# A change to a kernel

A Trainium2 kernel in raw Bass. Each change is traced through the code before it is run; then its result is given, and at the end why.

## The inputs

From the reference program:

~~~python
kernel_name = 'mk_xattn_ffn_d1_seqx_r8_21a750'
~~~

The reference program's inputs, by name, type and shape:

~~~text
x: float32 [16, 128, 256]
ctx_2048: float32 [16, 128, 256]
L0_xattn_Wq: float32 [256, 256]
L0_xattn_Wk: float32 [64, 256]
L0_xattn_Wv: float32 [64, 256]
L0_xattn_Wfc: float32 [256, 256]
L0_xattn_bfc: float32 [256]
L0_ffn_w_router: float32 [256, 16]
L0_ffn_we1: float32 [16, 256, 128]
L0_ffn_we3: float32 [16, 256, 128]
L0_ffn_we2: float32 [16, 128, 256]
L0_ffn_ws1: float32 [256, 512]
L0_ffn_ws3: float32 [256, 512]
L0_ffn_ws2: float32 [512, 256]
~~~

## The kernel

This version passes the check below. Parts that the changes do not touch are left out, as marked.

~~~python
import concourse.bass as bass
from concourse import mybir
from contextlib import ExitStack
P = 128
D = 256
KC = D // P
NB = 16
S = 128
T = NB * S
HD = 8
GROUPS, GH = 8, 4
HEADS = GROUPS * GH
QUADS = 4
HALVES = GROUPS // QUADS
PARTS = 3
GROUP_ROWS = QUADS * HD
ROWS = PARTS * GROUP_ROWS
SCALE = 1.0 / HD ** 0.5
EPS = 1e-5
CH = 512
NC = T // CH
CT = CH // P
E = 16
TOP = 4
SHARED = 4
UNITS = SHARED + E
WU = 3 * D
EARLY = 6
QCOLS = HALVES * GH * S
STACKS = 4
PAIRS = GROUPS // 2
PR = PAIRS
QR = 2
VW = 32
GR = 3
SR = 4
LATE = 3
def build(nc, x, ctxT, WqT, WkT, WvT, WfcT, bfc, wr, W, out):
    f32, f32r, f16, bf16 = mybir.dt.float32, mybir.dt.float32r, mybir.dt.float16, mybir.dt.bfloat16
    ALU, ACT, AX = mybir.AluOpType, mybir.ActivationFunctionType, mybir.AxisListType.X
    q_dram = nc.dram_tensor("q_scratch", [ROWS, HALVES * GH, T], f32, kind="Internal").ap()
    cw_dram = nc.dram_tensor("share_scratch", [E, T], f32, kind="Internal").ap()
    x_t = x.rearrange("(b p) d -> p b d", p=P)
    out_t = out.rearrange("(b p) d -> p b d", p=P)
    ctx_t = ctxT.rearrange("(k p) t -> p k t", p=P)
    def weight_view(w):
        return w.rearrange("(k p) n -> p k n", p=P)
    with ExitStack() as ctx:
        def sb(name, shape, dt, where=ctx):
            return where.enter_context(nc.sbuf_tensor(name, shape, dt))
        def sem(name):
            return ctx.enter_context(nc.semaphore(name))
# ... lines 53 to 55 left out
        mv = sb("mv", [P, NB, 2], f32)
        rstd = sb("rstd", [P, NB], f32)
        var = sb("var", [P, NB], f32)
        root = sb("root", [P, NB], f32)
        warm = sb("warm", [P, 1], f32)
        shift = sb("shift", [P, NB], f32)
        newton = sb("newton", [P, NB], f32)
        wr_raw = sb("wr_raw", [P, KC, E], f32)
        wr_cut = sb("wr_cut", [P, KC, 2, E], f32r)
        pair = sb("pair", [2 * E, E], f32)
        raw = [sb(f"raw{i}", [P, WU], f32) for i in range(2)]
        Wu = [sb(f"W{u}", [P, 2, WU], f32r) for u in range(EARLY)]
        att = ExitStack()
        with att:
            wq = sb("wq", [P, KC, D], f32, att)
            wk = sb("wk", [P, KC, HALVES * ROWS], f32, att)
            wv = sb("wv", [P, KC, GROUPS * HD], f32, att)
            wfc = sb("wfc", [P, KC, D], f32, att)
            bias = sb("bias", [P, D], f32, att)
            cT = sb("cT", [P, KC, T], f32, att)
            xn = sb("xn", [P, CT, D], f32, att)
            xT = sb("xT", [P, KC, CH], f32, att)
            qhl = [sb(f"qhl{c}", [P, HALVES, 2, CH], f32r, att) for c in range(QR)]
            kst = sb("kst", [P, HALVES, T], f32r, att)
            minus_hi = sb("minus_hi", [P, 1], f32, att)
            in_part = sb("in_part", [P, PARTS, QUADS], f32, att)
            own = sb("own", [P, QUADS], f32, att)
            vres = sb("vres", [P, CT, GROUPS, HD], f32, att)
            V3 = sb("V3", [P, NB, GROUPS, VW], bf16, att)
            qs = [sb(f"qs{i}", [P, QCOLS], f32r, att) for i in range(STACKS)]
            ks = [sb(f"ks{i}", [P, QUADS, HALVES, S], f32r, att) for i in range(STACKS)]
            p32 = [sb(f"p32_{i}", [P, 2 * GH * S], f32, att) for i in range(PR)]
            phi = [sb(f"phi_{i}", [P, 2 * GH * S], f16, att) for i in range(PR)]
            plo = [sb(f"plo_{i}", [P, 2 * GH * S], f16, att) for i in range(PR)]
            mx = [sb(f"mx{i}", [P, QUADS, HALVES, GH], f32, att) for i in range(STACKS)]
            mrow = [sb(f"mrow{i}", [HEADS, P], f32r, att) for i in range(STACKS)]
            rden = sb("rden", [P, HEADS // 2], f32, att)
            osum = sb("osum", [P, HEADS // 2, HD], f32, att)
            O = sb("O", [P, D], f32, att)
            OT = sb("OT", [P, KC, P], f32, att)
        ex = ExitStack()
        with ex:
            Wu += [sb(f"W{u}", [P, 2, WU], f32r, ex) for u in range(EARLY, UNITS - LATE)]
            x2hi = sb("x2hi", [P, KC, T], f32r, ex)
            x2lo = sb("x2lo", [P, KC, T], f32r, ex)
            cwT = sb("cwT", [E, T], f32, ex)
            shares = [sb(f"shares{i}", [P, CH], f32, ex) for i in range(SR)]
            h = [sb(f"h{i}", [P, CH], f32, ex) for i in range(2)]
            ghi = [sb(f"ghi{i}", [P, CH], f32r, ex) for i in range(GR)]
            glo = [sb(f"glo{i}", [P, CH], f32r, ex) for i in range(GR)]
            router = ExitStack()
            with router:
                xn2 = [sb(f"xn2_{i}", [P, CT, D], f32, router) for i in range(2)]
                lg = sb("lg", [P, NB, E], f32, router)
                pr = sb("pr", [P, NB, E], f32, router)
                above = sb("above", [P, NB, E], f32, router)
                tie = sb("tie", [P, NB, E], f32, router)
                rank = [sb("rank", [P, NB, E], f32, router), lg]
                top8 = sb("top8", [P, NB, 8], f32, router)
                cw = sb("cw", [P, NB, E], f32, router)
                one = sb("one", [P, NB, 1], f32, router)
            Wu += [sb(f"W{u}", [P, 2, WU], f32r, ex) for u in range(UNITS - LATE, UNITS)]
        logitsT = [xn2[c // 2][0:2 * E, 2 * (c % 2):2 * (c % 2) + 2, :].rearrange("p t d -> p (t d)") for c in range(NC)]
        ysb = [raw[m][:, 0:CH] for m in range(KC)]
        def banks(shapes):
            with ExitStack() as here:
                return [here.enter_context(nc.psum_tensor(name, shape, f32)) for name, shape in shapes]
        psQ0, psQ1, psT, psK, psV = banks([("psQ0", [P, CH]), ("psQ1", [P, CH]), ("psT", [P, KC, CH]),
                                           ("psK", [ROWS, CH]), ("psV", [P, 2 * CT, GROUPS * HD])])
        psQ = [psQ0, psQ1]
        psST0, psST1, psO, psM, psS0, psS1 = banks([
            ("psST0", [P, 2 * GH * S]), ("psST1", [P, 2 * GH * S]), ("psO", [P, HEADS // 2, VW]), ("psM", [P, 2 * D]),
            ("psS0", [P, GH * S]), ("psS1", [P, GH * S])])
        psS, psST = [psS0, psS1], [psST0, psST1]
        psH0, psH1, psG0, psG1, psC0, psC1, psY0, psY1 = banks([
            (name, [P, CH]) for name in ("psH0", "psH1", "psG0", "psG1", "psC0", "psC1", "psY0", "psY1")])
        psH, psG, psC, psY = [psH0, psH1], [psG0, psG1], [psC0, psC1], [psY0, psY1]
        x2_banks = [psC, psY]
        x_in = [sem(f"x_in{c}") for c in range(NC)]
        ctx_in = [sem(f"ctx_in{c}") for c in range(NC)]
        wq_in, wk_in, wv_in, wfc_in, bias_in, wr_in = (sem(n) for n in (
            "wq_in", "wk_in", "wv_in", "wfc_in", "bias_in", "wr_in"))
        raw_in = [sem(f"raw_in{i}") for i in range(2)]
        ident_zero, ident_made, fill_made = sem("ident_zero"), sem("ident_made"), sem("fill_made")
        ks_zero, ks_ready, ks_made = sem("ks_zero"), sem("ks_ready"), sem("ks_made")
        ks_other_made, own_made = sem("ks_other_made"), sem("own_made")
        part_ones, part_made = sem("part_ones"), sem("part_made")
        dve_steps = sem("dve_steps")
        warm_made, var_made, root_made = sem("warm_made"), sem("var_made"), sem("root_made")
        rstd_made = sem("rstd_made")
        xn_made, xT_psum, xT_made = sem("xn_made"), sem("xT_psum"), sem("xT_made")
        k_psum, v_psum, q_psum = sem("k_psum"), sem("v_psum"), sem("q_psum")
# ... lines 148 to 156 left out
        oT_psum, oT_made, fc_done, x1_made = sem("oT_psum"), sem("oT_made"), sem("fc_done"), sem("x1_made")
        w_hi, w_lo, wr_made = sem("w_hi"), sem("w_lo"), sem("wr_made")
        x2_psum, x2_hi_made, x2_lo_made = sem("x2_psum"), sem("x2_hi_made"), sem("x2_lo_made")
        logitsT_psum, logitsT_made = sem("logitsT_psum"), sem("logitsT_made")
# ... lines 161 to 164 left out
        up_done, gate_done, silu_done, prod_done = sem("up_done"), sem("gate_done"), sem("silu_done"), sem("prod_done")
# ... lines 166 to 168 left out
            def __init__(self, eng, s):
                self.eng, self.s, self.n = eng, s, 0
            def link(self, ins):
                ins.then_inc(self.s, 1)
                self.n = self.n + 1
                self.eng.wait_ge(self.s, self.n)
        def known(v):
            return isinstance(v, int)
        def wait(eng, s, v):
            if not known(v) or v > 0:
                eng.wait_ge(s, v)
        def batches(eng, body, peeled=1):
            for b in range(peeled):
                body(b, b % STACKS, b // STACKS)
            with eng.Fori(0, (NB - STACKS) // STACKS) as i:
                for u in range(peeled, STACKS + peeled):
                    body(STACKS * i + u, u % STACKS, i + u // STACKS)
            for b in range(NB - STACKS + peeled, NB):
                body(b, b % STACKS, b // STACKS)
        CUTS = ((0, 1), (2, 3), (4, 5), ())
        Q_PART, K_PART = (0, 1, 0), (0, 0, 1)
        def first(b):
            return known(b) and b == 0
        def last(b):
            return known(b) and b == NB - 1
        def slot_after(slot, turn, by):
            return (slot + by) % STACKS, turn + (slot + by) // STACKS
        def exists(b):
            return not known(b) or 0 <= b < NB
        STACKED = 16 * PARTS * HALVES
        def g_slot_used(n, u):
            return n - (GR - 1) if u >= GR else n - (UNITS % GR) + 1 if u < UNITS % GR else n - (UNITS % GR) - GR + 1
        block = ctx.enter_context(nc.Block())
        @block.sync
        def _(sp):
            for c in range(NC):
                cs, bs = slice(c * CH, (c + 1) * CH), slice(c * CT, (c + 1) * CT)
                sp.dma_start(cT[:, :, cs], ctx_t[:, :, cs]).then_inc(ctx_in[c], 16)
                sp.dma_start(xres[:, bs, :], x_t[:, bs, :]).then_inc(x_in[c], 16)
            sp.dma_start(bias[:], bfc.partition_broadcast(P)).then_inc(bias_in, 16)
            sp.dma_start(wfc[:], weight_view(WfcT)).then_inc(wfc_in, 16)
            sp.dma_start(wr_raw[:], weight_view(wr)).then_inc(wr_in, 16)
            def load_stack(b, slot):
                sp.dma_start(qs[slot][0:ROWS, :].bitcast(f32).rearrange("p (g t) -> p g t", t=S),
                             q_dram.rearrange("p g (b t) -> p g b t", t=S)[:, :, bass.ds(b, 1), :]
                             .rearrange("p g b t -> p g (b t)")).then_inc(stack_in[slot], 16)
            def store(c, part):
                for half in range(HALVES):
                    sp.dma_start(q_dram[part * GROUP_ROWS:(part + 1) * GROUP_ROWS, half * GH:(half + 1) * GH,
                                        c * CH:(c + 1) * CH].rearrange("r j t -> j r t"),
                                 qhl[c % QR][:, half, Q_PART[part], :].bitcast(f32)).then_inc(stacked[c], 16)
            def load_row(b, slot):
                sp.wait_ge(row_made, b + 1)
                sp.dma_start(qs[slot][ROWS:ROWS + QUADS, :].bitcast(f32), mrow[slot][:].bitcast(f32))\
                  .then_inc(row_in[slot], 16)
            for c in range(NC):
                if c == NC - 1:
                    sp.wait_ge(fill_made, STACKS)
                    load_row(0, 0)
                sp.wait_ge(q_hi_made, HALVES * (c + 1))
                for part in (0, 2):
                    store(c, part)
                sp.wait_ge(q_lo_made, HALVES * (c + 1))
                store(c, 1)
                if c == 0:
                    sp.wait_ge(stacked[0], STACKED)
                    for b in range(STACKS):
                        load_stack(b, b)
            def sp_batch(b, slot, turn):
                if not first(b):
                    load_row(b, slot)
                if first(b):
                    for c in range(1, NC):
                        sp.wait_ge(stacked[c], STACKED)
                elif exists(b + STACKS - 1):
                    sp.wait_ge(st_psum, PAIRS * b)
                    load_stack(b + STACKS - 1, (slot + STACKS - 1) % STACKS)
            batches(sp, sp_batch)
            def store_out(c):
                bs = bass.ds(c * CT, CT)
                sp.wait_ge(final, 2 * (c + 1))
                sp.dma_start(out_t[:, bs, :], xres[:, bs, :]).then_inc(stored, 16)
            def load_shares(c, es):
                for e in es:
                    wait(sp, prod_done, UNITS * c + SHARED + e + 1 - (SR if e >= SR else SR + SHARED))
                    sp.dma_start(shares[e % SR][:], cw_dram[e, :][bass.ds(c * CH, CH)].partition_broadcast(P))\
                      .then_inc(share_in[e % SR], 16)
            for c in range(NC):
                cs = slice(c * CH, (c + 1) * CH)
                sp.wait_ge(cwT_made, c + 1)
                sp.dma_start(cw_dram[:, cs], cwT[:, cs]).then_inc(cw_stored[c], 16)
                if c == 0:
                    sp.wait_ge(cw_stored[0], 16)
                    load_shares(0, range(SR))
            load_shares(0, range(SR, E))
            for c in range(1, NC):
                sp.wait_ge(cw_stored[c], 16)
            with sp.Fori(1, NC) as c:
                load_shares(c, range(SR))
                store_out(c - 1)
                load_shares(c, range(SR, E))
            store_out(NC - 1)
            sp.wait_ge(stored, 16 * NC)
        @block.scalar
        def _(act):
            act.dma_start(wk[:], weight_view(WkT)).then_inc(wk_in, 16)
            act.dma_start(wv[:], weight_view(WvT)).then_inc(wv_in, 16)
            act.dma_start(wq[:], weight_view(WqT)).then_inc(wq_in, 16)
            def roots(c, bs):
                act.wait_ge(var_made, c + 1)
                act.activation(root[:, bs], var[:, bs], ACT.Sqrt).then_inc(root_made, 1)
            act.wait_ge(warm_made, 1)
            act.activation(warm[:], warm[:], ACT.Sqrt)
            def high_k(c, half):
                act.wait_ge(k_psum, HALVES * c + half + 1)
                act.activation(kst[0:ROWS, half, c * CH:(c + 1) * CH], psK[:], ACT.Copy).then_inc(k_hi_made, 1)
            def norm_x(c):
                act.wait_ge(rstd_made, c + 1)
                wait(act, xT_psum, c)
                for t in range(CT):
                    b = c * CT + t
                    act.activation(xn[:, t, :], xres[:, b, :], ACT.Identity, bias=shift[:, b:b + 1],
                                   scale=rstd[:, b:b + 1]).then_inc(xn_made, 1)
            def high_w(u):
                act.wait_ge(raw_in[u % 2], 16 * (u // 2 + 1))
                act.activation(Wu[u][:, 0, :], raw[u % 2][:], ACT.Copy).then_inc(w_hi, 1)
            def block_keys(b, slot):
                for quad in range(QUADS - 1, QUADS):
                    ins = act.activation(ks[slot][0:ROWS, quad, :, :], kst[0:ROWS, :, bass.ds(b * S, S)].bitcast(f32),
                                         ACT.Copy, scale=own[0:ROWS, quad:quad + 1])
                ins.then_inc(ks_other_made, 1)
            roots(0, slice(0, CT))
            for c in range(NC):
# ... lines 302 to 305 left out
                wait(act, q_psum, 2 * c)
                act.activation(xT[:], psT[:], ACT.Copy).then_inc(xT_made, 1)
                if c + 1 < NC:
                    roots(c + 1, slice((c + 1) * CT, (c + 2) * CT))
# ... lines 310 to 312 left out
                for half in range(HALVES):
                    act.wait_ge(q_psum, 2 * c + half + 1)
                    if half == 0 and c >= QR:
                        act.wait_ge(stacked[c - QR], STACKED)
                    act.activation(qhl[c % QR][:, half, 0, :], psQ[half][:], ACT.Copy).then_inc(q_hi_made, 1)
                for u in CUTS[c]:
                    high_w(u)
                if c == 0:
                    act.wait_ge(own_made, 1)
                    act.wait_ge(k_lo_made, HALVES)
                if c < 2:
                    block_keys(c, c)
            act.wait_ge(k_lo_made, HALVES * NC)
            def act_oT(b):
                act.wait_ge(oT_psum, b + 1)
                act.activation(OT[:].rearrange("p k t -> p (k t)"), psM[:, 0:D], ACT.Copy).then_inc(oT_made, 1)
            def act_batch(b, slot, turn):
                for p in range(PAIRS):
                    n, r = PAIRS * b + p, p
                    if p == 1 and exists(b + 2):
                        block_keys(b + 2, (slot + 2) % STACKS)
                    act.wait_ge(st_psum, n + 1)
                    wait(act, pv_done, n - PR + 1)
                    act.activation(phi[r][:], psST[p % 2][:], ACT.Exp, scale=SCALE).then_inc(phi_made, 1)
                    wait(act, plo_made, n - PR + 1)
                    act.activation(p32[r][:], psST[p % 2][:], ACT.Exp, scale=SCALE).then_inc(p32_made, 1)
                    if p == 3 and exists(b - 1):
                        act_oT(b - 1)
            batches(act, act_batch, peeled=2)
            act_oT(NB - 1)
            roots(NC, slice(0, NB))
            def high_x2(c):
                act.wait_ge(x2_psum, c + 1)
                for k in range(KC):
                    act.activation(x2hi[:, k, c * CH:(c + 1) * CH], x2_banks[c % 2][k][:], ACT.Copy)\
                       .then_inc(x2_hi_made, 1)
            def silu(n, u):
                act.wait_ge(up_done, n + 1)
                wait(act, glo_made, n - 1)
                act.activation(h[u % 2][:], psH[u % 2][:], ACT.Silu).then_inc(silu_done, 1)
            def high_g(n, u):
                act.wait_ge(prod_done, n + 1)
                wait(act, down_done, g_slot_used(n, u))
                act.activation(ghi[u % GR][:], h[u % 2][:], ACT.Copy).then_inc(ghi_made, 1)
            high_x2(0)
            high_x2(1)
            silu(0, 0)
            high_x2(2)
            high_g(0, 0)
            high_x2(3)
            silu(1, 1)
            high_g(1, 1)
            for c in range(NC):
                act.wait_ge(logitsT_psum, c + 1)
                act.activation(logitsT[c], psC[c % 2][0:2 * E, :], ACT.Copy)\
                   .then_inc(logitsT_made, 1)
            act.wait_ge(shifted, 1)
            act.activation(pr[:], lg[:], ACT.Exp).then_inc(exps, 1)
            for u in range(2, SHARED):
                silu(u, u)
                high_g(u, u)
            for c in range(NC):
                act.wait_ge(cwT_psum, c + 1)
                act.activation(cwT[:, c * CH:(c + 1) * CH], psC[c % 2][0:E, :], ACT.Copy).then_inc(cwT_made, 1)
            def act_y(c):
                act.wait_ge(down_done, UNITS * (c + 1))
                for m in range(KC):
                    act.activation(ysb[m], psY[m][:], ACT.Copy).then_inc(y_made, 1)
            def act_chunk(c):
                for u in range(SHARED if first(c) else 0, UNITS):
                    silu(UNITS * c + u, u)
                    high_g(UNITS * c + u, u)
                    if u == 1:
                        act_y(c - 1)
# ... lines 387 to 391 left out
        def _(pool):
# ... lines 393 to 396 left out
            def load_raw(u):
                wait(pool, w_lo, u - 1)
                pool.dma_start(raw[u % 2][:], W[u]).then_inc(raw_in[u % 2], 16)
            def cut_lo(u):
                pool.wait_ge(w_hi, u + 1)
                pool.tensor_tensor(Wu[u][:, 1, :], raw[u % 2][:], Wu[u][:, 0, :].bitcast(f32), ALU.subtract)\
                    .then_inc(w_lo, 1)
                if u + 2 < UNITS:
                    load_raw(u + 2)
# ... lines 406 to 415 left out
            for slot in range(STACKS):
# ... lines 417 to 421 left out
                pool.affine_select(out=rows, in_=rows.bitcast(f32), compare_op=ALU.not_equal, fill=-1.0, base=0,
                                   pattern=[[-1, QUADS], [0, HALVES * S]], channel_multiplier=1).then_inc(ks_ready, 1)
                pool.wait_ge(ks_ready, slot + 1)
            pool.wait_ge(bias_in, 16)
# ... lines 426 to 432 left out
            def pool_batch(b, slot, turn):
                for p in range(PAIRS):
                    n, r = PAIRS * b + p, p
                    pool.wait_ge(p32_made, n + 1)
                    wait(pool, pv_done, n - PR + 1)
                    pool.tensor_tensor(plo[r][:], p32[r][:], phi[r][:], ALU.subtract).then_inc(plo_made, 1)
            batches(pool, pool_batch)
            pool.wait_ge(x1_made, NB)
            for u in range(EARLY, UNITS):
                cut_lo(u)
        @block.vector
        def _(dve):
            steps = Steps(dve, dve_steps)
            def variances(bs):
                for b in range(bs.start, bs.stop):
                    ins = dve.bn_aggr(mv[:, b, :], stats[:, b, :])
                steps.link(ins)
                dve.tensor_scalar(var[:, bs], mv[:, bs, 1], EPS, None, ALU.add).then_inc(var_made, 1)
            def make_rstd(times, bs):
                dve.wait_ge(root_made, times)
                steps.link(dve.reciprocal(rstd[:, bs], root[:, bs]))
                steps.link(dve.tensor_tensor(newton[:, bs], rstd[:, bs], rstd[:, bs], ALU.mult))
                steps.link(dve.tensor_tensor(newton[:, bs], newton[:, bs], var[:, bs], ALU.mult))
                steps.link(dve.tensor_scalar(newton[:, bs], newton[:, bs], -0.5, 1.5, ALU.mult, ALU.add))
                steps.link(dve.tensor_tensor(rstd[:, bs], rstd[:, bs], newton[:, bs], ALU.mult))
                dve.scalar_tensor_tensor(shift[:, bs], mv[:, bs, 0], -1.0, rstd[:, bs], ALU.mult, ALU.mult)\
                   .then_inc(rstd_made, 1)
            def cut_hi(u):
                dve.wait_ge(raw_in[u % 2], 16 * (u // 2 + 1))
                dve.tensor_copy(Wu[u][:, 0, :], raw[u % 2][:]).then_inc(w_hi, 1)
            def normed(to, b):
                return dve.tensor_scalar(to, xres[:, b, :], mv[:, b, 0:1], rstd[:, b:b + 1], ALU.subtract, ALU.mult)
            def maximum(b, g, slot):
                dve.wait_ge(s_psum, GROUPS * b + g + 1)
                if g == 0:
                    wait(dve, maxT_psum, b - STACKS + 2)
                dve.tensor_reduce(mx[slot][:, :, g // GH, g % GH], psS[g % 2][:].rearrange("p (q t) -> p q t", q=QUADS),
                                  AX, ALU.max).then_inc(max_made, 1)
            def max_row(b, slot):
                dve.wait_ge(maxT_psum, b + 1)
                dve.tensor_copy(mrow[slot][:], psM[0:HEADS, 0:P]).then_inc(row_made, 1)
            def first_maxima(i):
                for g in (2 * i, 2 * i + 1):
                    maximum(0, g, 0)
# ... lines 477 to 480 left out
            def tiles(c):
                return slice(c * CT, (c + 1) * CT)
            def stats_x(c):
                dve.wait_ge(x_in[c], 16)
                for b in range(c * CT, (c + 1) * CT):
                    ins = dve.bn_stats(stats[:, b, :], xres[:, b, :])
                steps.link(ins)
                variances(tiles(c))
            def keys_lo(c, half):
                here = kst[0:ROWS, half, c * CH:(c + 1) * CH]
                dve.wait_ge(k_hi_made, HALVES * c + half + 1)
                dve.scalar_tensor_tensor(here, here.bitcast(f32), minus_hi[0:ROWS, :], psK[:], ALU.mult, ALU.add)\
                   .then_inc(k_lo_made, 1)
            def block_keys(b, slot):
                for quad in range(QUADS - 1):
                    ins = dve.tensor_scalar(ks[slot][0:ROWS, quad, :, :],
                                            kst[0:ROWS, :, bass.ds(b * S, S)].bitcast(f32),
                                            own[0:ROWS, quad:quad + 1], None, ALU.mult)
                ins.then_inc(ks_made, 1)
            def values_cut(c):
                dve.wait_ge(v_psum, c + 1)
                vps = psV[:, 0:CT, :].rearrange("p t (g d) -> p t g d", g=GROUPS)
                part = [V3[:, c * CT:(c + 1) * CT, :, HD * i:HD * (i + 1)] for i in range(3)]
                steps.link(dve.tensor_copy(part[0], vps))
                steps.link(dve.tensor_tensor(vres[:], vps, part[0], ALU.subtract))
                steps.link(dve.tensor_copy(part[1], vres[:]))
                steps.link(dve.tensor_tensor(vres[:], vres[:], part[1], ALU.subtract))
                dve.tensor_copy(part[2], vres[:]).then_inc(v_made, 1)
            def maxima_in(c, i):
                if c == NC - 1:
                    first_maxima(i)
# ... lines 512 to 516 left out
            for c in range(NC):
# ... lines 518 to 527 left out
                for half in range(HALVES):
                    dve.wait_ge(q_hi_made, HALVES * c + half + 1)
                    if half == 0 and c >= QR:
                        dve.wait_ge(stacked[c - QR], STACKED)
                    dve.tensor_tensor(qhl[c % QR][:, half, 1, :], psQ[half][:], qhl[c % QR][:, half, 0, :].bitcast(f32),
                                      ALU.subtract).then_inc(q_lo_made, 1)
# ... lines 534 to 537 left out
                if c == 0:
                    dve.wait_ge(k_lo_made, HALVES)
                if c < 2:
                    block_keys(c, c)
            def combine(b, half):
                dve.wait_ge(pv_done, PAIRS * b + 2 * half + 2)
                wait(dve, half_made, 2 * b + half)
                dve.reciprocal(rden[:], psO[:, :, 3 * HD])
                dve.tensor_reduce(osum[:], psO[:, :, 0:3 * HD].rearrange("p h (s d) -> p h d s", s=3), AX, ALU.add)\
                   .then_inc(o_read, 1)
                dve.wait_ge(o_read, 2 * b + half + 1)
                if half == 0:
                    wait(dve, oT_psum, b)
                dve.tensor_tensor(O[:, half * P:(half + 1) * P].rearrange("p (h d) -> p h d", d=HD), osum[:],
                                  rden[:].unsqueeze(2).broadcast_to([P, HEADS // 2, HD]), ALU.mult)\
                   .then_inc(half_made, 1)
            def x1_tile(b):
                return xres[:, bass.ds(b, 1), :].rearrange("p b d -> p (b d)")
            def residual(b):
                dve.wait_ge(fc_done, b + 1)
                dve.tensor_tensor(x1_tile(b), psM[:, D:2 * D], x1_tile(b), ALU.add).then_inc(x1_made, 1)
            def x1_stats(b):
                dve.wait_ge(x1_made, b + 1)
                dve.bn_stats(stats[:, bass.ds(b, 1), :].rearrange("p b s -> p (b s)"), x1_tile(b))
            def dve_batch(b, slot, turn):
# ... lines 563 to 577 left out
                if exists(b - 2):
                    residual(b - 2)
                if exists(b - 1):
                    combine(b - 1, 1)
                if exists(b + 2):
                    for g in (0, 1):
                        maximum(b + 2, g, two_on)
                if exists(b + 2):
                    maximum(b + 2, 2, two_on)
                if exists(b - 2):
                    x1_stats(b - 2)
            for g in range(3):
                maximum(1, g, 1)
            dve.wait_ge(bias_added, NC)
            batches(dve, dve_batch, peeled=2)
            combine(NB - 1, 0)
            residual(NB - 2)
            combine(NB - 1, 1)
            residual(NB - 1)
            x1_stats(NB - 2)
            x1_stats(NB - 1)
            steps.link(dve.tensor_copy(newton[:], rstd[:]))
            def products(c, u):
                hu, n = h[u % 2][:], UNITS * c + u
                dve.wait_ge(silu_done, n + 1)
                dve.wait_ge(gate_done, n + 1)
                if u < SHARED:
                    dve.scalar_tensor_tensor(hu, hu, 1.0 / (TOP + 1), psG[u % 2][:], ALU.mult, ALU.mult)\
                       .then_inc(prod_done, 1)
                else:
                    steps.link(dve.tensor_tensor(hu, hu, psG[u % 2][:], ALU.mult))
                    e = u - SHARED
                    dve.wait_ge(share_in[e % SR], 16 * (E // SR * c + e // SR + 1))
                    dve.tensor_tensor(hu, hu, shares[e % SR][:], ALU.mult).then_inc(prod_done, 1)
            def low_g(n, u):
                dve.wait_ge(ghi_made, n + 1)
                wait(dve, down_done, g_slot_used(n, u))
                dve.tensor_tensor(glo[u % GR][:], h[u % 2][:], ghi[u % GR][:].bitcast(f32), ALU.subtract)\
                   .then_inc(glo_made, 1)
            def norm_x2(c):
                wait(dve, x2_psum, c - 1)
                for t in range(CT):
                    normed(xn2[c % 2][:, t, :], c * CT + t).then_inc(xn_made, 1)
            def low_x2(c):
                for k in range(KC):
                    dve.wait_ge(x2_hi_made, KC * c + k + 1)
                    here = slice(c * CH, (c + 1) * CH)
                    dve.tensor_tensor(x2lo[:, k, here], x2_banks[c % 2][k][:], x2hi[:, k, here].bitcast(f32),
                                      ALU.subtract).then_inc(x2_lo_made, 1)
            variances(slice(0, NB))
            make_rstd(NC + 1, slice(0, NB))
            dve.wait_ge(rstd_made, NC + 1)
            norm_x2(0)
            norm_x2(1)
            dve.wait_ge(wr_in, 16)
            steps.link(dve.tensor_copy(wr_cut[:, :, 0, :], wr_raw[:]))
            dve.tensor_tensor(wr_cut[:, :, 1, :], wr_raw[:], wr_cut[:, :, 0, :].bitcast(f32), ALU.subtract)
            dve.tensor_tensor(pair[:], ident[0:2 * E, 0:E], ident[0:2 * E, E:2 * E], ALU.add).then_inc(wr_made, 1)
            low_x2(0)
            norm_x2(2)
            low_x2(1)
            norm_x2(3)
            products(0, 0)
            low_x2(2)
            low_g(0, 0)
            low_x2(3)
            products(0, 1)
            cut_hi(EARLY)
            low_g(1, 1)
            cut_hi(EARLY + 1)
            dve.wait_ge(logits, 1)
            lps = psC[0][:, 0:NB * E].rearrange("p (b e) -> p b e", e=E)
            per_expert = [P, NB, E]
            steps.link(dve.tensor_reduce(one[:, :, 0], lps, AX, ALU.max))
            dve.tensor_tensor(lg[:], lps, one[:].broadcast_to(per_expert), ALU.subtract).then_inc(shifted, 1)
            dve.wait_ge(exps, 1)
            steps.link(dve.tensor_reduce(one[:, :, 0], pr[:], AX, ALU.add))
            steps.link(dve.reciprocal(one[:], one[:]))
            steps.link(dve.tensor_tensor(pr[:], pr[:], one[:].broadcast_to(per_expert), ALU.mult))
            for b in range(NB):
                ins = dve.max(top8[:, b, :], pr[:, b, :])
            steps.link(ins)
            fourth = top8[:, :, TOP - 1:TOP].broadcast_to(per_expert)
# ... lines 661 to 678 left out
            steps.link(dve.tensor_scalar(one[:], one[:], TOP / (TOP + 1.0), None, ALU.mult))
            dve.tensor_tensor(cw[:], lg[:], one[:].broadcast_to(per_expert), ALU.mult).then_inc(cw_made, 1)
            def add_y(c):
                dve.wait_ge(yT_psum, c + 1)
                for i in range(2):
                    here = xres[:, bass.ds(c * CT + 2 * i, 2), :].rearrange("p b d -> p (b d)")
                    dve.tensor_tensor(here, psC[i][:], here, ALU.add).then_inc(final, 1)
            for u in range(3, UNITS):
                products(0, u)
# ... lines 688 to 702 left out
        def _(pe):
            mm = pe.matmul
            def scores(b, g, slot, turn):
                if g == 0:
                    pe.wait_ge(stack_in[slot], 16 * (turn + 1))
                    pe.wait_ge(ks_made, b + 1)
                    pe.wait_ge(ks_other_made, b + 1)
                    if known(b) and b == 0:
                        pe.wait_ge(ks_ready, STACKS)
                wait(pe, max_made, GROUPS * b + g - 1)
                mm(psS[g % 2][:], qs[slot][0:ROWS, g * S:(g + 1) * S], ks[slot][0:ROWS, :, g // GH, :],
                   start=True, stop=True).then_inc(s_psum, 1)
            def maxima_T(b, slot):
                pe.wait_ge(max_made, GROUPS * (b + 1))
                pe.transpose(psM[0:HEADS, 0:P], mx[slot][:].rearrange("p q h j -> p (q h j)"), ident[:]).then_inc(maxT_psum, 1)
            def keys(c, half):
                wait(pe, k_lo_made, HALVES * c + half)
                for k in range(KC):
                    ins = mm(psK[:], wk[:, k, half * ROWS:(half + 1) * ROWS], cT[:, k, c * CH:(c + 1) * CH],
                             start=k == 0, stop=k == KC - 1)
                ins.then_inc(k_psum, 1)
            def scores_in(c, i):
                if c == NC - 1:
                    for g in (2 * i, 2 * i + 1):
                        scores(0, g, 0, 0)
            def queries(c, half):
                wait(pe, q_lo_made, HALVES * (c - 1) + half + 1)
                for k in range(KC):
                    ins = mm(psQ[half][:], wq[:, k, half * P:(half + 1) * P], xT[:, k, :],
                             start=k == 0, stop=k == KC - 1)
                ins.then_inc(q_psum, 1)
            def x_turned(c):
                if c == 0:
                    pe.wait_ge(ident_made, 1)
                wait(pe, xT_made, c)
                for t in range(CT):
                    pe.wait_ge(xn_made, c * CT + t + 1)
                    for k in range(KC):
                        ins = pe.transpose(psT[:, k, t * P:(t + 1) * P], xn[:, t, k * P:(k + 1) * P], ident[:])
                ins.then_inc(xT_psum, 1)
            def values_of(c):
                if c == 0:
                    pe.wait_ge(wv_in, 16)
                wait(pe, v_made, c)
                for t in range(CT):
                    for k in range(KC):
                        ins = mm(psV[:, t, :], cT[:, k, (c * CT + t) * P:(c * CT + t + 1) * P], wv[:, k, :],
                                 start=k == 0, stop=k == KC - 1)
                ins.then_inc(v_psum, 1)
# ... lines 752 to 773 left out
            def scores_T(b, p, slot, turn):
                wait(pe, p32_made, PAIRS * b + p - 1)
                if p == 0:
                    pe.wait_ge(row_in[slot], 16 * (turn + 1))
                for i in range(2):
                    g = 2 * p + i
                    half = g // QUADS
                    ins = mm(psST[p % 2][:, i * GH * S:(i + 1) * GH * S], ks[slot][:, g % QUADS, half, :],
                             qs[slot][:, half * GH * S:(half + 1) * GH * S], start=True, stop=True)
                ins.then_inc(st_psum, 1)
            def values(b, p):
                r = p
                if p % 2 == 0:
                    wait(pe, o_read, 2 * b + p // 2)
                pe.wait_ge(phi_made, PAIRS * b + p + 1)
                pe.wait_ge(plo_made, PAIRS * b + p + 1)
                for i in range(2 * GH):
                    g = 2 * p + i // GH
                    v = V3[:, bass.ds(b, 1), g, 0:3 * HD + 1].rearrange("p b d -> p (b d)")
                    to = psO[:, (p % 2) * 2 * GH + i, 0:3 * HD + 1]
                    mm(to, phi[r][:, i * S:(i + 1) * S], v, start=True, stop=False)
                    ins = mm(to, plo[r][:, i * S:(i + 1) * S], v, start=False, stop=True)
                ins.then_inc(pv_done, 1)
            def transpose_O(b):
                pe.wait_ge(half_made, 2 * (b + 1))
                pe.wait_ge(row_made, min(b + 3, NB) if known(b) else b + 3)
                for k in range(KC):
                    ins = pe.transpose(psM[:, k * P:(k + 1) * P], O[:, k * P:(k + 1) * P], ident[:])
                ins.then_inc(oT_psum, 1)
            def project(b):
                pe.wait_ge(oT_made, b + 1)
                for k in range(KC):
                    ins = mm(psM[:, D:2 * D], OT[:, k, :], wfc[:, k, :], start=k == 0, stop=k == KC - 1)
                ins.then_inc(fc_done, 1)
            def pe_batch(b, slot, turn):
# ... lines 809 to 826 left out
                if exists(b - 1):
                    values(b - 1, 3)
                if exists(b + 2):
                    scores(b + 2, 0, *two_on)
# ... lines 831 to 834 left out
                scores_T(b, 3, slot, turn)
                values(b, 0)
                if exists(b - 1):
                    transpose_O(b - 1)
                if exists(b + 2):
                    scores(b + 2, 2, *two_on)
            for g in range(3):
                scores(1, g, 1, 0)
            pe.wait_ge(xT_made, NC)
            pe.wait_ge(k_lo_made, HALVES * NC)
            pe.wait_ge(q_lo_made, HALVES * NC)
            pe.wait_ge(wfc_in, 16)
            batches(pe, pe_batch, peeled=2)
            project(NB - 2)
            for p in (1, 2, 3):
                values(NB - 1, p)
            transpose_O(NB - 1)
            project(NB - 1)
            def transpose_x2(c):
                wait(pe, x2_lo_made, KC * (c - 1))
                for t in range(CT):
                    pe.wait_ge(xn_made, NB + c * CT + t + 1)
                    for k in range(KC):
                        ins = pe.transpose(x2_banks[c % 2][k][:, t * P:(t + 1) * P],
                                           xn2[c % 2][:, t, k * P:(k + 1) * P], ident[:])
                ins.then_inc(x2_psum, 1)
            def router_logits():
                pe.wait_ge(wr_made, 1)
                pe.wait_ge(x2_lo_made, KC * NC)
                for c in range(NC):
                    wait(pe, logitsT_made, c - 1)
                    i = 0
                    for k in range(KC):
                        for xs in (x2hi, x2lo):
                            ins = mm(psC[c % 2][0:2 * E, :], wr_cut[:, k, :, :].rearrange("p a e -> p (a e)"), xs[:, k, c * CH:(c + 1) * CH],
                                     start=i == 0, stop=i == 2 * KC - 1)
                            i += 1
                    ins.then_inc(logitsT_psum, 1)
                pe.wait_ge(logitsT_made, NC)
                for b in range(NB):
                    ins = mm(psC[0][:, b * E:(b + 1) * E], logitsT[b // CT][:, (b % CT) * P:(b % CT + 1) * P], pair[:],
                             start=True, stop=True)
                ins.then_inc(logits, 1)
            def cut_products(to, w, col, c):
                i = 0
                for k in range(KC):
                    at = w[:, 0, col + k * P:col + (k + 1) * P], w[:, 1, col + k * P:col + (k + 1) * P]
                    for ws, xv in ((at[0], x2hi), (at[1], x2hi), (at[0], x2lo)):
                        ins = mm(to, ws, xv[:, k, bass.ds(c * CH, CH)], start=i == 0, stop=i == 3 * KC - 1)
                        i += 1
                return ins
            def up(c, u):
                n = UNITS * c + u
                pe.wait_ge(w_lo, u + 1)
                wait(pe, silu_done, n - 1)
                cut_products(psH[u % 2][:], Wu[u], 0, c).then_inc(up_done, 1)
                wait(pe, prod_done, n - 1)
                cut_products(psG[u % 2][:], Wu[u], D, c).then_inc(gate_done, 1)
            def down(c, u):
                if u == 0:
                    wait(pe, y_made, KC * c)
                pe.wait_ge(glo_made, UNITS * c + u + 1)
                for m in range(KC):
                    at = 2 * D + m * P
                    i = 0
                    for wp, gs in ((0, ghi), (1, ghi), (0, glo)):
                        ins = mm(psY[m][:], Wu[u][:, wp, at:at + P], gs[u % GR][:], start=u == 0 and i == 0,
                                 stop=u == UNITS - 1 and i == 2)
                        i += 1
                ins.then_inc(down_done, 1)
            def transpose_y(c):
                pe.wait_ge(y_made, KC * (c + 1))
                pe.wait_ge(prod_done, UNITS * (c + 1))
                for t in range(CT):
                    for m in range(KC):
                        ins = pe.transpose(psC[t // 2][:, ((t % 2) * KC + m) * P:((t % 2) * KC + m + 1) * P],
                                           ysb[m][:, t * P:(t + 1) * P], ident[:])
                ins.then_inc(yT_psum, 1)
            def pe_chunk(c, start=0):
                for u in range(start, UNITS):
                    up(c, u)
                    if u < 2:
                        down(c - 1, UNITS - 2 + u)
                    else:
                        if u == 2 and not first(c):
                            transpose_y(c - 1)
                        down(c, u - 2)
                    if u == SHARED and first(c):
                        weights_T()
            def weights_T():
                pe.wait_ge(cw_made, 1)
                for c in range(NC):
                    wait(pe, cwT_made, c - 1)
                    for t in range(CT):
                        ins = pe.transpose(psC[c % 2][0:E, t * P:(t + 1) * P], cw[:, c * CT + t, :], ident[:])
                    ins.then_inc(cwT_psum, 1)
            transpose_x2(0)
            transpose_x2(1)
            pe.wait_ge(x2_lo_made, KC)
            up(0, 0)
            transpose_x2(2)
            transpose_x2(3)
            up(0, 1)
            router_logits()
            pe_chunk(0, 2)
            with pe.Fori(1, NC) as c:
                pe_chunk(c)
            down(NC - 1, UNITS - 2)
            down(NC - 1, UNITS - 1)
            transpose_y(NC - 1)
def kernel(x, ctx_2048, L0_xattn_Wq, L0_xattn_Wk, L0_xattn_Wv, L0_xattn_Wfc, L0_xattn_bfc, L0_ffn_w_router,
           L0_ffn_we1, L0_ffn_we3, L0_ffn_we2, L0_ffn_ws1, L0_ffn_ws3, L0_ffn_ws2):
# ... lines 947 to 949 left out
    def halves_of(w):
        return np.concatenate([w[..., k * P:(k + 1) * P, :] for k in range(KC)], axis=-1)
    def columns(w):
        return np.stack([w[:, u * P:(u + 1) * P] for u in range(SHARED)])
# ... lines 954 to 968 left out
    for name, v in arrays.items():
        v = np.ascontiguousarray(v)
        given[f"in_{name}"] = v
        args[name] = nc.dram_tensor(f"in_{name}", v.shape, mybir.dt.from_np(v.dtype), kind="ExternalInput").ap()
    out = nc.dram_tensor("out_0", (T, D), mybir.dt.float32, kind="ExternalOutput").ap()
# ... lines 974 to 977 left out
~~~

## The check

Each version is built for the chip and then run in the instruction-level simulator with its race detector on. The run must end, and the outputs must be finite and agree with the reference within bounds. A version can fail by a data race, a semaphore race, a deadlock, NaN or inf, wrong values, a read of memory that it has not written, or a refusal by the build. The simulator fills memory that was never written with NaN and refuses most reads of bytes that still belong to an earlier tile. The race detector takes semaphore waits and drains, with what follows from them, as order. Queue order serves between TensorE's matmuls and transposes, except in the row-tile case below; on another engine it does not order a compute instruction's write after an earlier compute instruction's read, whatever the distance. It also counts as data races, when nothing orders them, two engines on one PSUM bank and 32-partition quadrant, reads included; two matmuls from different row tiles of one tiling mode into one bank and quadrant; and two Pool instructions in which different Q7 cores both read or both write the same 16 partitions, the cores being counted from each operand's start partition. A wait on an engine's compute instruction covers its earlier compute instructions. Most reads of SBUF or PSUM bytes last written under another tensor's name are refused, padding included.

## Change 1, to the kernel above

~~~diff
--- before.py
+++ after.py
@@ -34,7 +34,7 @@
 VW = 32
 GR = 3
 SR = 4
-LATE = 3
+LATE = 2
 def build(nc, x, ctxT, WqT, WkT, WvT, WfcT, bfc, wr, W, out):
     f32, f32r, f16, bf16 = mybir.dt.float32, mybir.dt.float32r, mybir.dt.float16, mybir.dt.bfloat16
     ALU, ACT, AX = mybir.AluOpType, mybir.ActivationFunctionType, mybir.AxisListType.X
@@ -65,17 +65,18 @@
         pair = sb("pair", [2 * E, E], f32)
         raw = [sb(f"raw{i}", [P, WU], f32) for i in range(2)]
         Wu = [sb(f"W{u}", [P, 2, WU], f32r) for u in range(EARLY)]
+        xn = sb("xn", [P, CT, D], f32)
+        xT = sb("xT", [P, KC, CH], f32)
+        xn2 = [xn[:], xT[:].rearrange("p k (i d) -> p (k i) d", d=D)]
         att = ExitStack()
         with att:
+            cT = sb("cT", [P, KC, T], f32, att)
+            qhl = [sb(f"qhl{c}", [P, HALVES, 2, CH], f32r, att) for c in range(QR)]
             wq = sb("wq", [P, KC, D], f32, att)
             wk = sb("wk", [P, KC, HALVES * ROWS], f32, att)
             wv = sb("wv", [P, KC, GROUPS * HD], f32, att)
             wfc = sb("wfc", [P, KC, D], f32, att)
             bias = sb("bias", [P, D], f32, att)
-            cT = sb("cT", [P, KC, T], f32, att)
-            xn = sb("xn", [P, CT, D], f32, att)
-            xT = sb("xT", [P, KC, CH], f32, att)
-            qhl = [sb(f"qhl{c}", [P, HALVES, 2, CH], f32r, att) for c in range(QR)]
             kst = sb("kst", [P, HALVES, T], f32r, att)
             minus_hi = sb("minus_hi", [P, 1], f32, att)
             in_part = sb("in_part", [P, PARTS, QUADS], f32, att)
@@ -95,9 +96,9 @@
             OT = sb("OT", [P, KC, P], f32, att)
         ex = ExitStack()
         with ex:
-            Wu += [sb(f"W{u}", [P, 2, WU], f32r, ex) for u in range(EARLY, UNITS - LATE)]
             x2hi = sb("x2hi", [P, KC, T], f32r, ex)
             x2lo = sb("x2lo", [P, KC, T], f32r, ex)
+            Wu += [sb(f"W{u}", [P, 2, WU], f32r, ex) for u in range(EARLY, UNITS - LATE)]
             cwT = sb("cwT", [E, T], f32, ex)
             shares = [sb(f"shares{i}", [P, CH], f32, ex) for i in range(SR)]
             h = [sb(f"h{i}", [P, CH], f32, ex) for i in range(2)]
@@ -105,7 +106,6 @@
             glo = [sb(f"glo{i}", [P, CH], f32r, ex) for i in range(GR)]
             router = ExitStack()
             with router:
-                xn2 = [sb(f"xn2_{i}", [P, CT, D], f32, router) for i in range(2)]
                 lg = sb("lg", [P, NB, E], f32, router)
                 pr = sb("pr", [P, NB, E], f32, router)
                 above = sb("above", [P, NB, E], f32, router)
@@ -130,7 +130,7 @@
         psH0, psH1, psG0, psG1, psC0, psC1, psY0, psY1 = banks([
             (name, [P, CH]) for name in ("psH0", "psH1", "psG0", "psG1", "psC0", "psC1", "psY0", "psY1")])
         psH, psG, psC, psY = [psH0, psH1], [psG0, psG1], [psC0, psC1], [psY0, psY1]
-        x2_banks = [psC, psY]
+        x2_banks = [psY, psC]
         x_in = [sem(f"x_in{c}") for c in range(NC)]
         ctx_in = [sem(f"ctx_in{c}") for c in range(NC)]
         wq_in, wk_in, wv_in, wfc_in, bias_in, wr_in = (sem(n) for n in (
@@ -186,6 +186,7 @@
             for b in range(NB - STACKS + peeled, NB):
                 body(b, b % STACKS, b // STACKS)
         CUTS = ((0, 1), (2, 3), (4, 5), ())
+        SOON, REST = slice(0, (NC - 1) * CT), slice((NC - 1) * CT, NB)
         Q_PART, K_PART = (0, 1, 0), (0, 0, 1)
         def first(b):
             return known(b) and b == 0
@@ -339,8 +340,6 @@
                     if p == 3 and exists(b - 1):
                         act_oT(b - 1)
             batches(act, act_batch, peeled=2)
-            act_oT(NB - 1)
-            roots(NC, slice(0, NB))
             def high_x2(c):
                 act.wait_ge(x2_psum, c + 1)
                 for k in range(KC):
@@ -354,18 +353,20 @@
                 act.wait_ge(prod_done, n + 1)
                 wait(act, down_done, g_slot_used(n, u))
                 act.activation(ghi[u % GR][:], h[u % 2][:], ACT.Copy).then_inc(ghi_made, 1)
+            roots(NC, SOON)
             high_x2(0)
+            act_oT(NB - 1)
             high_x2(1)
+            roots(NC + 1, REST)
+            high_x2(2)
             silu(0, 0)
-            high_x2(2)
             high_g(0, 0)
             high_x2(3)
             silu(1, 1)
             high_g(1, 1)
             for c in range(NC):
                 act.wait_ge(logitsT_psum, c + 1)
-                act.activation(logitsT[c], psC[c % 2][0:2 * E, :], ACT.Copy)\
-                   .then_inc(logitsT_made, 1)
+                act.activation(logitsT[c], psY[c % 2][0:2 * E, :], ACT.Copy).then_inc(logitsT_made, 1)
             act.wait_ge(shifted, 1)
             act.activation(pr[:], lg[:], ACT.Exp).then_inc(exps, 1)
             for u in range(2, SHARED):
@@ -590,13 +591,6 @@
                 maximum(1, g, 1)
             dve.wait_ge(bias_added, NC)
             batches(dve, dve_batch, peeled=2)
-            combine(NB - 1, 0)
-            residual(NB - 2)
-            combine(NB - 1, 1)
-            residual(NB - 1)
-            x1_stats(NB - 2)
-            x1_stats(NB - 1)
-            steps.link(dve.tensor_copy(newton[:], rstd[:]))
             def products(c, u):
                 hu, n = h[u % 2][:], UNITS * c + u
                 dve.wait_ge(silu_done, n + 1)
@@ -624,21 +618,30 @@
                     here = slice(c * CH, (c + 1) * CH)
                     dve.tensor_tensor(x2lo[:, k, here], x2_banks[c % 2][k][:], x2hi[:, k, here].bitcast(f32),
                                       ALU.subtract).then_inc(x2_lo_made, 1)
-            variances(slice(0, NB))
-            make_rstd(NC + 1, slice(0, NB))
-            dve.wait_ge(rstd_made, NC + 1)
-            norm_x2(0)
-            norm_x2(1)
+            variances(SOON)
+            combine(NB - 1, 0)
+            residual(NB - 2)
+            make_rstd(NC + 1, SOON)
             dve.wait_ge(wr_in, 16)
             steps.link(dve.tensor_copy(wr_cut[:, :, 0, :], wr_raw[:]))
             dve.tensor_tensor(wr_cut[:, :, 1, :], wr_raw[:], wr_cut[:, :, 0, :].bitcast(f32), ALU.subtract)
             dve.tensor_tensor(pair[:], ident[0:2 * E, 0:E], ident[0:2 * E, E:2 * E], ALU.add).then_inc(wr_made, 1)
+            norm_x2(0)
+            combine(NB - 1, 1)
+            norm_x2(1)
             low_x2(0)
+            residual(NB - 1)
+            x1_stats(NB - 2)
+            x1_stats(NB - 1)
+            steps.link(dve.tensor_copy(newton[:], rstd[:]))
+            variances(REST)
             norm_x2(2)
             low_x2(1)
+            make_rstd(NC + 2, REST)
+            dve.wait_ge(rstd_made, NC + 2)
             norm_x2(3)
+            low_x2(2)
             products(0, 0)
-            low_x2(2)
             low_g(0, 0)
             low_x2(3)
             products(0, 1)
@@ -846,12 +849,10 @@
             pe.wait_ge(wfc_in, 16)
             batches(pe, pe_batch, peeled=2)
             project(NB - 2)
-            for p in (1, 2, 3):
-                values(NB - 1, p)
-            transpose_O(NB - 1)
-            project(NB - 1)
             def transpose_x2(c):
                 wait(pe, x2_lo_made, KC * (c - 1))
+                if c == 1:
+                    pe.wait_ge(x1_made, NB)
                 for t in range(CT):
                     pe.wait_ge(xn_made, NB + c * CT + t + 1)
                     for k in range(KC):
@@ -860,13 +861,14 @@
                 ins.then_inc(x2_psum, 1)
             def router_logits():
                 pe.wait_ge(wr_made, 1)
-                pe.wait_ge(x2_lo_made, KC * NC)
                 for c in range(NC):
+                    pe.wait_ge(x2_lo_made, KC * (c + 1))
                     wait(pe, logitsT_made, c - 1)
                     i = 0
                     for k in range(KC):
                         for xs in (x2hi, x2lo):
-                            ins = mm(psC[c % 2][0:2 * E, :], wr_cut[:, k, :, :].rearrange("p a e -> p (a e)"), xs[:, k, c * CH:(c + 1) * CH],
+                            ins = mm(psY[c % 2][0:2 * E, :], wr_cut[:, k, :, :].rearrange("p a e -> p (a e)"),
+                                     xs[:, k, c * CH:(c + 1) * CH],
                                      start=i == 0, stop=i == 2 * KC - 1)
                             i += 1
                     ins.then_inc(logitsT_psum, 1)
@@ -928,13 +930,18 @@
                     for t in range(CT):
                         ins = pe.transpose(psC[c % 2][0:E, t * P:(t + 1) * P], cw[:, c * CT + t, :], ident[:])
                     ins.then_inc(cwT_psum, 1)
+            values(NB - 1, 1)
+            values(NB - 1, 2)
+            values(NB - 1, 3)
             transpose_x2(0)
-            transpose_x2(1)
+            transpose_O(NB - 1)
+            project(NB - 1)
             pe.wait_ge(x2_lo_made, KC)
             up(0, 0)
+            transpose_x2(1)
             transpose_x2(2)
+            up(0, 1)
             transpose_x2(3)
-            up(0, 1)
             router_logits()
             pe_chunk(0, 2)
             with pe.Fori(1, NC) as c:
~~~

### Trace

1. The diff, hunk by hunk.
   - LATE goes from 3 to 2, so W17 is allocated before the router scope.
   - `xn` and `xT` (4096 B per partition each) move to the outer scope, and `xn2` becomes two views of them.
   - `cT` and `qhl` move to the front of `att`; `x2hi` and `x2lo` move to the front of `ex`.
   - The router scope loses its own `xn2`.
   - `x2_banks` becomes `[psY, psC]`.
   - SOON (tiles 0..11) and REST (12..15) are added.
   - Scalar: `roots` is split in two, `act_oT(NB - 1)` follows `high_x2(0)`, `silu(0, 0)` follows `high_x2(2)`, and `logitsT` is read from psY.
   - Vector: the tail of the batches is interleaved with `variances`, `make_rstd`, `norm_x2` and `low_x2`.
   - Tensor: the tail is interleaved with `transpose_x2`, a wait `x1_made >= NB` is added for c == 1, the router writes psY, and its wait on `x2_lo_made` becomes per chunk.

2. Views. `xT` is [128, 2, 512]; `"p k (i d) -> p (k i) d"` with d=256 gives [128, 4, 256], contiguous. `logitsT[c]` takes partitions 0..31 and two tiles, 512 columns, of these views. Writes and reads stay under the names `xn` and `xT`. The old readers, PE in `x_turned` and `queries`, finished long before Vector, which has since waited on `pv_done`, writes them.

3. Overlays. `cT` is 16384 B and `qhl` 2 x 8192 B, so `x2hi` lies on `cT` and `x2lo` on `qhl`. PE read `cT` only in the prologue. The store DMAs out of `qhl` are covered by SP's `sp.wait_ge(stacked[c], STACKED)`, before the later stack loads that PE waits for. W6 falls on `wq`, `wk`, `wv` and `wfc` (2048+1536+512+2048 = 6144 B); its first writer `cut_hi(EARLY)` comes after `residual(NB - 1)`, which waited for the last `project`, and its other writer, GpSimd's `cut_lo`, waits for `w_hi` and so follows it. These overlays hold.

4. Space. The `ex` peak holds 14 W tensors (86016 B), x2hi and x2lo (32768), cwT and shares (16384), h, ghi and glo (16384): 151552 B. The outer scope grows by 8192 B. Its printed tensors come to about 43.9 KB before the change, plus whatever lines 53 to 55 hold, `xres` among them. If `xres`, `ident` and `stats` are 16384+512+384 B, the total is about 212768 B before and 220960 B after, against the roughly 208 KiB (212992 B) that the Trainium skill's page "SBUF — State Buffer" gives as usable beside the descriptor scratch. The allocation lines and the construction of `nc` are left out, so the limit in force cannot be settled; a refusal remains a real risk.

5. Counts. `var_made` reaches 4 in the prologue, 5 with SOON and 6 with REST; `roots(NC, SOON)` waits for 5 and `roots(NC + 1, REST)` for 6. `root_made` gives 5 and 6 to the two `make_rstd` calls, and `rstd_made` gives 6 = NC + 2. `norm_x2(0)` needs no wait on `rstd_made`, as it reads `rstd` after `steps.link`. The stats of tile 11 are covered because Vector's later `x1_stats(12)` waits on `x1_made`, which `residual(12)` raises after them.

6. Can the tail deadlock? PE's `values(15, 2)` needs `o_read` 31, from `combine(15, 0)`, which needs `pv_done` 62, from `values(15, 1)`. `transpose_x2(0)` needs `norm_x2(0)`, which follows `roots(NC, SOON)`. `transpose_O(15)` needs `combine(15, 1)`, and `project(15)` needs `act_oT(15)` after `high_x2(0)`. `roots(NC + 1, REST)` follows `high_x2(1)`, whose transposes need only `x1_made` 16 and `norm_x2(1)`. No cycle appears.

7. PSUM by bank. The attention set is psST0 in banks 0-1, psST1 in 2-3, psO in 4, psM in 5, psS in 6-7. The last set is psH 0-1, psG 2-3, psC 4-5, psY 6-7. `transpose_x2(0)` writes 6-7, where the last maxima precede `norm_x2(0)` on Vector. `transpose_x2(1)` writes 4-5 and is held by `pe.wait_ge(x1_made, NB)`; `residual(15)` is last on psM, and `combine(15, 1)` comes earlier on psO. `up(0, 0)` writes banks 0 and 2 after `x2_lo_made` 2, which follows Scalar's final exponentials. All these are ordered.

8. Does the router wait for chunk 2's readers of psY? Chunk 2 uses `x2_banks[0]`, so `transpose_x2(2)` fills banks 6 and 7. Scalar reads both in `high_x2(2)`, and Vector reads both in `low_x2(2)`, raising `x2_lo_made` to 5 and 6. Next on PE come `up(0, 1)`, with no positive wait on those readers, and `transpose_x2(3)`, which waits for `x2_lo_made` 4 and `xn_made` up to 32.

9. Could `xn_made` 32 close it? Vector's order is `norm_x2(3)` and then `low_x2(2)`, so 32 arrives before `low_x2(2)` has issued. `norm_x2(3)` itself waits only for `x2_psum` 2, saying nothing of `high_x2(2)`.

10. The router then runs `pe.wait_ge(wr_made, 1)`, raised early on Vector, and `pe.wait_ge(x2_lo_made, KC * (c + 1))`, which is 2 for c=0 and is already met. `wait(pe, logitsT_made, -1)` is skipped. The matmul writes `psY[0][0:32]`, bank 6, quadrant 0, while `high_x2(2)` and `low_x2(2)` may still read `psY[0]`. For c=1 the wait is 4 and `psY[1]` in bank 7 is open the same way. The old wait for `KC * NC` = 8 covered all of these and is gone; only c=2 waits for 6, after the first two writes.

11. The page "PSUM — Partial Sum Buffer" of the Trainium skill says that a TensorE write and another engine's read in one bank and quadrant collide rather than stall. Here the same bytes are also overwritten, and no order exists on any schedule.

12. Elsewhere, the logits product in `psC[0]` comes after `x2_lo_made` 8, and `logitsT` overwrites `xn` only after the transposes. The left-out parts of `dve_batch` and `pe_batch` do not bear on step 10. The forecast is a data race on psY between the router's first matmuls and the chunk 2 readers; a refusal for space would come earlier but rests on unseen lines.

Verdict before the run: it fails with a data race (chance of passing: 4 in 100).

### Result

The version was refused by the build.

~~~text
AssertionError: ran out of SBUF while allocating tensor rank (dt.float32[128, 16, 16]); need 1024B, have 64B (base=229280, top=229344)
  line 981, in kernel: build(nc, out=out, **args)
  line 113, in build: rank = [sb("rank", [P, NB, E], f32, router), lg]
  line 50, in sb: return where.enter_context(nc.sbuf_tensor(name, shape, dt))
~~~

## Trying a fix

The build refuses `rank`: 1024 B needed, 64 B left between base 229280 and top 229344. `lg`, `pr`, `above` and `tie` lie below it, so the router starts at 225184. Its 6720 B would end at 231904, and `W18` and `W19` (12288 B) at 237472, 8128 B too high. Moving `xn` and `xT` outside added 8192 B that no later weight reuses. A repair needs early scratch clear of live attention data, yet reusable. Put `xn` and `xT` after `qhl`, `xn2` after `x2lo`, and three late weights over that router scope. Moving router scratch alone cannot fit the weights. Step 10's separate race also needs mending: `router_logits` waits only for counts 2 and 4 while chunk 2's psY readers raise 6.

~~~diff
--- before.py
+++ after.py
@@ -35,5 +35,5 @@
 GR = 3
 SR = 4
-LATE = 2
+LATE = 3
 def build(nc, x, ctxT, WqT, WkT, WvT, WfcT, bfc, wr, W, out):
     f32, f32r, f16, bf16 = mybir.dt.float32, mybir.dt.float32r, mybir.dt.float16, mybir.dt.bfloat16
@@ -66,11 +66,10 @@
         raw = [sb(f"raw{i}", [P, WU], f32) for i in range(2)]
         Wu = [sb(f"W{u}", [P, 2, WU], f32r) for u in range(EARLY)]
-        xn = sb("xn", [P, CT, D], f32)
-        xT = sb("xT", [P, KC, CH], f32)
-        xn2 = [xn[:], xT[:].rearrange("p k (i d) -> p (k i) d", d=D)]
         att = ExitStack()
         with att:
             cT = sb("cT", [P, KC, T], f32, att)
             qhl = [sb(f"qhl{c}", [P, HALVES, 2, CH], f32r, att) for c in range(QR)]
+            xn = sb("xn", [P, CT, D], f32, att)
+            xT = sb("xT", [P, KC, CH], f32, att)
             wq = sb("wq", [P, KC, D], f32, att)
             wk = sb("wk", [P, KC, HALVES * ROWS], f32, att)
@@ -99,12 +98,7 @@
             x2hi = sb("x2hi", [P, KC, T], f32r, ex)
             x2lo = sb("x2lo", [P, KC, T], f32r, ex)
-            Wu += [sb(f"W{u}", [P, 2, WU], f32r, ex) for u in range(EARLY, UNITS - LATE)]
-            cwT = sb("cwT", [E, T], f32, ex)
-            shares = [sb(f"shares{i}", [P, CH], f32, ex) for i in range(SR)]
-            h = [sb(f"h{i}", [P, CH], f32, ex) for i in range(2)]
-            ghi = [sb(f"ghi{i}", [P, CH], f32r, ex) for i in range(GR)]
-            glo = [sb(f"glo{i}", [P, CH], f32r, ex) for i in range(GR)]
             router = ExitStack()
             with router:
+                xn2 = [sb(f"xn2_{i}", [P, CT, D], f32, router) for i in range(2)]
                 lg = sb("lg", [P, NB, E], f32, router)
                 pr = sb("pr", [P, NB, E], f32, router)
@@ -115,5 +109,11 @@
                 cw = sb("cw", [P, NB, E], f32, router)
                 one = sb("one", [P, NB, 1], f32, router)
-            Wu += [sb(f"W{u}", [P, 2, WU], f32r, ex) for u in range(UNITS - LATE, UNITS)]
+            W_late = [sb(f"W{u}", [P, 2, WU], f32r, ex) for u in range(UNITS - LATE, UNITS)]
+            Wu += [sb(f"W{u}", [P, 2, WU], f32r, ex) for u in range(EARLY, UNITS - LATE)] + W_late
+            cwT = sb("cwT", [E, T], f32, ex)
+            shares = [sb(f"shares{i}", [P, CH], f32, ex) for i in range(SR)]
+            h = [sb(f"h{i}", [P, CH], f32, ex) for i in range(2)]
+            ghi = [sb(f"ghi{i}", [P, CH], f32r, ex) for i in range(GR)]
+            glo = [sb(f"glo{i}", [P, CH], f32r, ex) for i in range(GR)]
         logitsT = [xn2[c // 2][0:2 * E, 2 * (c % 2):2 * (c % 2) + 2, :].rearrange("p t d -> p (t d)") for c in range(NC)]
         ysb = [raw[m][:, 0:CH] for m in range(KC)]
@@ -863,5 +863,5 @@
                 pe.wait_ge(wr_made, 1)
                 for c in range(NC):
-                    pe.wait_ge(x2_lo_made, KC * (c + 1))
+                    pe.wait_ge(x2_lo_made, KC * max(c + 1, NC - 1))
                     wait(pe, logitsT_made, c - 1)
                     i = 0
~~~

The total returns to 229280 B, below 229344. The router's 14912 B fit under the late weights' 18432 B. Early `xn2` writes fall on `xn` and `xT`, whose readers finished in the prologue; other moved tensors are written after `x1_made` 16. Router waits become 6, 6, 6 and 8, covering chunk 2's readers without a cycle. Remaining risk lies in left-out schedules and in an ordering fault that the refusal hid. Chance of passing: 85 in 100.

The patched version passed the check.

The run confirms that the patched version builds and passes; it was not run on a chip. The patch cures the overrun. It gives up `LATE = 2` and the outer `xn` and `xT`, but keeps the interleaved tail. The new router wait was not tested alone; for c=0 it asks for 6 where 5 covers `psY[0]`. Putting `low_x2(2)` before `norm_x2(3)` would also order those reads, through `xn_made` 32.

## Why change 1 failed

The rule is the builder's top, from the message: the tensors of all live scopes must fit below it. Before the change `xn` and `xT` ended with `att`, and `xn2` ended with the router scope, whose bytes the late W tensors reused; 64 B stayed free at the peak.

The patch also mends a second fault, which follows from the code and which no run showed: a TensorE write to a PSUM bank and quadrant needs a wait that covers every other engine's last read there.

On a chip. The build refuses this version, so no program exists and nothing reaches a chip.

The trace in hindsight. Step 4 went wrong. It formed 220960 B against about 208 KiB and closed with "the limit in force cannot be settled", and step 12 set the refusal aside as resting "on unseen lines". The largest shape it guessed follows from printed uses: `x1_tile(b)`, one tile of `xres`, is added to the D columns `psM[:, D:2 * D]` for NB tiles, giving 16384 B in f32. Its earlier total, 212768 B, sat just below that limit, so no outer growth of 8192 B could fit while the rest stayed as it was.

The 237472 of the first try's cause, less a 16 KiB scratch reserve, is 221088, 128 B from the trace's sum. That the reserve lies below the base is an inference; with it, the skill page's 208 KiB and the message agree within 32 B.

Steps 8 to 10 hold on the code, but the refusal kept them from being run. The patched version lacks that fault, since `KC * max(c + 1, NC - 1)` waits for 6; its pass does not show that the old wait would have failed.

To carry over. When a buffer moves from an inner scope to one that outlives it in a kernel already near its SBUF limit, add up each later scope's peak with the moved bytes. A total over the documented usable size forecasts a refusal, and tensors on lines left out can only add to it.
